# A change to a kernel

A Trainium2 kernel in raw Bass. Each change is traced through the code before it is run; then its result is given, and at the end why.

## The inputs

From the reference program:

~~~python
kernel_name = 'mk_xattn_seq_d2_seqx_r4_d5dc71'
~~~

The reference program's inputs, by name, type and shape:

~~~text
x: float32 [8, 512, 256]
ctx_1024: float32 [8, 512, 256]
L0_xattn_ln1_g: float32 [256]
L0_xattn_ln1_b: float32 [256]
L0_xattn_ln2_g: float32 [256]
L0_xattn_ln2_b: float32 [256]
L0_xattn_ln3_g: float32 [256]
L0_xattn_ln3_b: float32 [256]
L0_xattn_a1_wq: float32 [256, 256]
L0_xattn_a1_wk: float32 [256, 256]
L0_xattn_a1_wv: float32 [256, 256]
L0_xattn_a1_wo: float32 [256, 256]
L0_xattn_a1_bo: float32 [256]
L0_xattn_a2_wq: float32 [256, 256]
L0_xattn_a2_wk: float32 [256, 256]
L0_xattn_a2_wv: float32 [256, 256]
L0_xattn_a2_wo: float32 [256, 256]
L0_xattn_a2_bo: float32 [256]
L0_xattn_ff_w1: float32 [256, 2048]
L0_xattn_ff_b1: float32 [2048]
L0_xattn_ff_w2: float32 [1024, 256]
L0_xattn_ff_b2: float32 [256]
L0_xattn_d_q1: float32 [1]
L0_xattn_d_k1: float32 [1]
L0_xattn_d_v1: float32 [1]
L0_xattn_d_w1: float32 [1]
L0_xattn_d_q2: float32 [1]
L0_xattn_d_k2: float32 [1]
L0_xattn_d_v2: float32 [1]
L0_xattn_d_w2: float32 [1]
L1_xattn_sa_wq: float32 [256, 256]
L1_xattn_sa_bq: float32 [256]
L1_xattn_sa_wk: float32 [256, 256]
L1_xattn_sa_bk: float32 [256]
L1_xattn_sa_wv: float32 [256, 256]
L1_xattn_sa_bv: float32 [256]
L1_xattn_sa_wo: float32 [256, 256]
L1_xattn_sa_bo: float32 [256]
L1_xattn_ca_wq: float32 [256, 256]
L1_xattn_ca_bq: float32 [256]
L1_xattn_ca_wk: float32 [256, 256]
L1_xattn_ca_bk: float32 [256]
L1_xattn_ca_wv: float32 [256, 256]
L1_xattn_ca_bv: float32 [256]
L1_xattn_ca_wo: float32 [256, 256]
L1_xattn_ca_bo: float32 [256]
L1_xattn_ln1_g: float32 [256]
L1_xattn_ln1_b: float32 [256]
L1_xattn_ln2_g: float32 [256]
L1_xattn_ln2_b: float32 [256]
L1_xattn_ln3_g: float32 [256]
L1_xattn_ln3_b: float32 [256]
L1_xattn_router_w: float32 [256, 8]
L1_xattn_router_b: float32 [8]
L1_xattn_e_w1: float32 [8, 256, 1024]
L1_xattn_e_b1: float32 [8, 1024]
L1_xattn_e_w2: float32 [8, 1024, 256]
L1_xattn_e_b2: float32 [8, 256]
~~~

## The kernel

This version passes the check below. Parts that the changes do not touch are left out, as marked.

~~~python
import collections
from contextlib import ExitStack
import concourse.bass as bass
from concourse import mybir
ALU = mybir.AluOpType
ACT = mybir.ActivationFunctionType
AX = mybir.AxisListType
F32 = mybir.dt.float32
BF16 = mybir.dt.bfloat16
F16 = mybir.dt.float16
U32 = mybir.dt.uint32
I32 = mybir.dt.int32
P = 128
NBATCH, N, D, H = 8, 512, 256, 16
DH = D // H
KT = D // P
NT = N // P
HG = 4
NG = H // HG
SLOT = P // HG
FF = 4 * D
FT = FF // P
NE = 8
NTILES = NBATCH * NT
# ... lines 25 to 27 left out
WSLOTS = 4
# ... lines 29 to 35 left out
Q_PART = [0, 0, 1, 0, 2, 1]
K_PART = [0, 1, 0, 2, 0, 1]
PAIR_ROWS = DH * len(Q_PART)
SHIFT_ROWS = 3
UNITS = NG * NT * 2
# ... lines 41 to 46 left out
MEANS = {
    "S": "scores_filled", "M": "rowmax_found", "nb": "exp_bias_ready", "E": "probs_ready", "R": "rowsum_inverted",
    "Q": "probs_quantised", "T": "transposes_filled", "ev": "probs_t_ready", "AV": "quantised_sums_filled",
    "do": "quantised_out_drained", "A": "max_scores_filled", "am": "max_taken", "ms": "max_split", "MT": "max_turned",
    "mt": "max_rows_ready", "B": "shifted_scores_filled", "E2": "exp_ready", "AV2": "exact_sums_filled",
    "n1": "sums_turned_and_inverted", "n2": "sums_scaled", "n3": "exact_out_ready", "xT": "x_turned", "dT": "xT_ready",
    "cT": "ctx_turned", "dc": "cT_ready", "k": "k_filled", "dk": "k_drained", "q": "q_filled", "dq": "q_drained",
    "v": "v_filled", "dv": "v_rounded", "dV": "v_exact_ready", "y": "projection_filled", "dy": "residual_added",
    "g": "gate_filled", "dg": "gate_drained", "ge": "gelu_ready", "w": "value_filled", "dw": "product_ready",
# ... lines 56 to 60 left out
ON = {"PE": "S T AV A MT B AV2 xT cT k q v y g w z",
      "DVE": "M nb R ev am n1 n3 st dy dz ki qi vi dV dw",
      "ACT": "E do mt E2 dT dc dk dq dv dg ge",
      "POOL": "Q ms n2 rs xn gb bi spk spq",
# ... lines 65 to 92 stand in the diff
def due(kind, B, s):
    if kind in ("y", "dy"):
# ... lines 95 to 101 left out
        for which, m in line:
# ... lines 103 to 137 left out
def program_steps():
    room, part_line = rooms()
    steps = {}
    def step(kind, B, s, n, *behind):
        steps[(kind, B, s, n)] = [b for b in behind if b] + ([(kind, B, s, n - 1)] if n else [])
    def xn_left(kind, B, s):
        if (kind, B, s) not in room["xn"]:
# ... lines 145 to 148 left out
        if (B, s) not in room[name]:
# ... lines 150 to 155 left out
        which = name[0]
# ... lines 157 to 177 left out
    def project(B, s, which):
        a, stage = ("dc" if s in (1, 4) and which != "q" else "dT"), quant_before(B, s) if s < 2 else exact_before(B, s)
# ... lines 180 to 189 left out
        for m in range(KT):
# ... lines 191 to 201 left out
            if s >= 3:
                for i in range(3):
                    step("sp" + which, B, s, 3 * m + i, ("d" + which, B, s, m), i and ("sp" + which, B, s, 3 * m + i - 1))
                step("ps" + which, B, s, m, ("sp" + which, B, s, 3 * m + 2), stage and ("pk" + which, *stage, m))
                step("pk" + which, B, s, m, ("ps" + which, B, s, m), stage and ("B", *stage, 16 * m + 15))
        if s < 2:
# ... lines 208 to 218 stand in the diff
        return line[at - 1][1:] if at else None
    def exact_before(B, s):
# ... lines 221 to 226 left out
        return line[at - 1][1:] if at else None
    def quantised(B, s):
# ... lines 229 to 241 stand in the diff
                step("E", B, s, 2 * u + h, ("nb", B, s, u), 2 * u + h and ("E", B, s, 2 * u + h - 1), u >= 2 and ("Q", B, s, 2 * u - 4 + h))
# ... lines 243 to 257 stand in the diff
        same = lambda kind, n: ahead and ((kind, *ahead, n) if ahead[1] >= 3 else None)
        for n in range(NT * NG * HG):
            g = n // 16
            step("A", B, s, n, *([("pkk", B, s, n // 32), ("pkq", B, s, n // 32)] if n % 32 == 0 else []),
                 ("A", B, s, n - 1) if n else None, ("am", B, s, n - 2) if n >= 2 else tail("E", 2 * UNITS - 1))
            step("am", B, s, n, ("A", B, s, n), n % 16 == 0 and g >= 2 and ("ms", B, s, g - 2))
        for g in range(NG):
            step("ms", B, s, g, ("am", B, s, 16 * g + 15))
            step("MT", B, s, g, ("ms", B, s, g))
            step("mt", B, s, g, ("MT", B, s, g), g >= 2 and ("mr", B, s, g - 2))
# ... lines 268 to 283 stand in the diff
        turn(B, 0, [("xn", B, 0, 1)])
        for which in "kqv":
# ... lines 286 to 312 left out
        for which in "kqv":
# ... lines 314 to 324 left out
        norm(B, 5)
        step("ST", B, 5, 0, ("gb", B, 5, 1))
# ... lines 327 to 335 stand in the diff
    return (DRAINED_BY[kind], B, s, n // pieces_of(kind, s))
def program_order():
# ... lines 338 to 346 left out
    for e in steps:
        if not left[e]:
            waiting[ENGINE[e[0]]].append(e)
    free = dict.fromkeys(ON, 0.0)
# ... lines 351 to 355 left out
        kind, B, s, n = e
        best = None
        for bank in (7, 6):
# ... lines 359 to 367 left out
        kind, B, s, n = e
# ... lines 369 to 371 left out
    while len(order) < len(steps):
# ... lines 373 to 390 left out
        kind, B, s, n = e
        if kind in SERIAL_JOBS and n % pieces_of(kind, s) == 0:
            bank = bank_for(e)[0]
            held[bank] = e
            bank_of[e] = bank
        if kind in ("S", "A") and n == 0:
# ... lines 397 to 404 left out
        free[engine] = t + takes(*e)
        ended[e] = free[engine] + (LANDS[kind] if kind in LANDS else 0.0)
        order.append(e)
        for f in followers[e]:
            left[f] -= 1
            ready[f] = max(ready[f], ended[e] + (HOP if ENGINE[f[0]] != engine else 0.0))
            if not left[f]:
                waiting[ENGINE[f[0]]].append(f)
    return order, bank_of
def bank_table(order, bank_of):
    held, banks, waits_for = {}, {}, {}
# ... lines 416 to 426 stand in the diff
            mine = (5,)
        elif kind == "AV2" and i % NT == 0:
            mine = (6,)
        elif e in bank_of:
            mine = (bank_of[e],)
        else:
            continue
        waits_for[e] = [held[bank] if bank in held else None for bank in mine]
        for bank in mine:
# ... lines 436 to 440 left out
    for n, (kind, B, s, i) in enumerate(order):
        if kind in ("k", "q", "v"):
# ... lines 443 to 445 left out
        elif kind in ("g", "w"):
# ... lines 447 to 459 left out
def transformer(nc, scratch, x, ctx, w, mid, rows_in):
    ORDER, SERIAL_BANK = program_order()
    AT = {e: n for n, e in enumerate(ORDER)}
    NO, count = {}, collections.Counter()
    for e in ORDER:
        NO[e] = count[e[0]]
# ... lines 466 to 481 left out
    Q_STAGES = [(B, s) for kind, B, s, n in ORDER if kind == "S" and n == 0]
    X_STAGES = [(B, s) for kind, B, s, n in ORDER if kind == "A" and n == 0]
# ... lines 484 to 486 left out
    with ExitStack() as es:
        def sb(name, shape, dt):
            return es.enter_context(nc.sbuf_tensor(name, shape, dt))
# ... lines 490 to 496 stand in the diff
        cols = {n: sb("col_" + n, [P, KT], F32) for n in col_names}
        ffb1 = sb("ffb1", [P, 2 * FT], F32)
        step_in = sb("step_in", [P, 8], F32)
# ... lines 500 to 511 left out
        xn = sb("xn", [P, NT, D], F32)
        xT = sb("xT", [P, KT, N], F32)
        cT = sb("cT", [P, KT, N], F32)
# ... lines 515 to 521 left out
        qi = sb("qi", [P, KT, N], BF16)
# ... lines 523 to 525 left out
        kst = sb("kst", [P, H, N], BF16)
# ... lines 527 to 529 left out
        pq = sb("pq", [P, 2, 2, N], F16)
        big = sb("big", [P, 2 * HG * NT * N], BF16)
        probs_t = big[:, :].rearrange("p (b h j i) -> p b h j i", b=2, h=HG, j=NT)
# ... lines 533 to 540 stand in the diff
        rsum = sb("rsum", [P, 2, 2], F32)
        rinv = sb("rinv", [P, 2, 2], F32)
        rstep = sb("rstep", [P, 2, 2], F32)
        m32 = sb("m32", [P, 2, NT, HG], F32)
        m_res = sb("m_res", [P, 2, NT, HG], F32)
        mparts = sb("mparts", [P, 2, NT, HG, SHIFT_ROWS], BF16)
        mT = sb("mT", [HG * SHIFT_ROWS, 2, N], BF16)
# ... lines 548 to 556 stand in the diff
        s_ring = [sem(f"weight_piece_loaded{i}") for i in range(RING)]
        s_stored = sem("batch_stored")
# ... lines 559 to 563 left out
        SIG = {kind: sem(name) for kind, name in MEANS.items()}
        here = [0]
        def value_of(kind, B, s, n=0, part=None):
            per = PER[kind] if kind in PER else 1
            return per * NO[(kind, B, s, n)] + (per if part is None else part)
        def after(eng, kind, B, s, n=0, part=None):
            assert AT[(kind, B, s, n)] <= here[0], (ORDER[here[0]], kind, B, s, n)
            eng.wait_ge(SIG[kind], value_of(kind, B, s, n, part))
        def after_ordinal(eng, kind, n, part=None):
            if n >= 0:
                per = PER[kind] if kind in PER else 1
                eng.wait_ge(SIG[kind], per * n + (per if part is None else part))
        def bank_free(eng, e):
            seen = []
            for held in HELD[e]:
# ... lines 579 to 588 left out
                else:
                    after(eng, *drain_of(*held))
# ... lines 591 to 606 left out
        def piece(eng, B, s, kind, n):
            i = PIECE_OF[(B, s, kind, n)]
            eng.wait_ge(s_ring[i % RING], 16 * (i // RING) + 16)
            return wring[:, i % RING, :, :]
        def bank(e):
            kind, B, s, n = e
            return ps[:, BANKS[(kind, B, s, n - n % pieces_of(kind, s))][0], :]
        def causal(s):
# ... lines 615 to 624 stand in the diff
            def load_piece(i):
                B, s, kind, n = PIECE_KEYS[i]
# ... lines 627 to 632 left out
                elif kind in "gw":
                    c = (FF if kind == "g" else 0) + n * D
                    src = w["ff_w1"][:, c:c + D].rearrange("(k p) n -> p k n", p=P)
# ... lines 636 to 668 stand in the diff
            for at, e in enumerate(ORDER):
                here[0] = at
# ... lines 671 to 676 left out
                if kind == "LC":
                    xn_free(sp, e)
                    sp.dma_start(xn[:, :, :], ctx[B].rearrange("(t p) d -> p t d", p=P)).then_inc(s_c, 16)
                if kind in ("psk", "psq"):
# ... lines 681 to 683 left out
                    stage = before(X_STAGES, B, s)
                    if stage:
# ... lines 686 to 691 stand in the diff
                    sp.wait_ge(s_parts[slot % 2], 16 * (slot // 2) + 16)
                    stage = before(X_STAGES, B, s)
                    if stage:
# ... lines 695 to 700 left out
                if kind == "mr":
                    g = n
                    after(sp, "mt", B, s, g)
                    for h in range(HG):
                        sp.dma_start(qst[PAIR_ROWS:PAIR_ROWS + SHIFT_ROWS, HG * g + h, :],
                                     mT[SHIFT_ROWS * h:SHIFT_ROWS * (h + 1), g % 2, :]).then_inc(s_shift[g % 2], 16)
                if kind == "ST":
# ... lines 708 to 717 stand in the diff
            nc.gpsimd.memset(head_row[:, :], 1.0).then_inc(s_set, 1)
            nc.gpsimd.memset(eps[:, :], EPS).then_inc(s_set, 1)
# ... lines 720 to 728 stand in the diff
                                    base=0, pattern=[[-1, P]], channel_multiplier=1).then_inc(s_set, 1)
            nc.gpsimd.affine_select(out=hide_future_t[:, :], in_=hide_future_t[:, :], compare_op=ALU.is_ge, fill=MASKED,
                                    base=0, pattern=[[1, P]], channel_multiplier=-1).then_inc(s_set, 1)
# ... lines 732 to 742 stand in the diff
                if kind == "rs":
                    after(pool, "st", B, s, 1)
                    nc.gpsimd.tensor_tensor(ve[:, s, :], mv[:, s, :, 1], eps[:, :], ALU.add).then_inc(SIG["rs"], 1)
                    nc.gpsimd.tensor_scalar(minus_mean[:, s, :], mv[:, s, :, 0], -1.0, 0.0, ALU.mult, ALU.add).then_inc(SIG["rs"], 1)
                    pool.wait_ge(SIG["rs"], value_of("rs", B, s, 0, 1))
                    nc.gpsimd.tensor_tensor(rstd[:, s, :], ve[:, s, :], minus_half[:, :], ALU.pow).then_inc(SIG["rs"], 1)
                if kind == "xn":
# ... lines 750 to 752 left out
                    for t in (2 * n, 2 * n + 1):
                        src = X[:, B % 3, t, :]
# ... lines 755 to 760 stand in the diff
                if kind == "gb":
                    gain, bias = ("l1_ln1_g", "l1_ln1_b") if s == 4 else ("l1_ln2_g", "l1_ln2_b")
                    after(pool, "xn", B, s, n)
                    nc.gpsimd.tensor_tensor(two, two, row(gain), ALU.mult).then_inc(SIG["gb"], 1)
                    after(pool, "gb", B, s, n, 1)
                    nc.gpsimd.tensor_tensor(two, two, row(bias), ALU.add).then_inc(SIG["gb"], 1)
                if kind == "bi":
# ... lines 768 to 771 left out
                    nc.gpsimd.tensor_tensor(two, two, row(BIAS_ROW[s]), ALU.add).then_inc(SIG["bi"], 1)
                if kind == "Q":
                    u, h, i = n // 2, n % 2, NO[e] // 2
                    if h == 0:
                        after(pool, "R", B, s, u)
                        after_ordinal(pool, "Q", NO[e] - 3)
                        nc.gpsimd.tensor_tensor(rstep[:, u % 2, :], rinv[:, u % 2, :],
                                                inv_step[:, 4 * s + 3:4 * s + 4].broadcast_to([P, 2]), ALU.mult).then_inc(s_steps, 1)
                        pool.wait_ge(s_steps, i + 1)
                        after_ordinal(pool, "T", i - 2)
                    nc.gpsimd.tensor_scalar(pq[:, u % 2, h, :], probs[:, u % 2, h, :], rstep[:, u % 2, h:h + 1],
                                            HALF_ROUND, ALU.mult, ALU.add).then_inc(SIG["Q"], 1)
# ... lines 784 to 796 left out
                if kind == "ms":
# ... lines 798 to 801 left out
                    nc.gpsimd.tensor_copy(dst[:, :, :, 0], src).then_inc(SIG["ms"], 1)
                    pool.wait_ge(SIG["ms"], value_of("ms", B, s, g, 1))
                    nc.gpsimd.tensor_tensor(res, src, dst[:, :, :, 0], ALU.subtract).then_inc(SIG["ms"], 1)
                    pool.wait_ge(SIG["ms"], value_of("ms", B, s, g, 2))
                    nc.gpsimd.tensor_copy(dst[:, :, :, 1], res).then_inc(SIG["ms"], 1)
                    pool.wait_ge(SIG["ms"], value_of("ms", B, s, g, 3))
# ... lines 808 to 830 stand in the diff
                here[0] = at
                kind, B, s, n = e
                if kind == "st":
# ... lines 834 to 839 left out
                    for i in range(2):
                        nc.vector.bn_stats(bn6[:, s, 2 * n + i, :], X[:, B % 3, 2 * n + i, :]).then_inc(SIG["st"], 1)
                    for i in range(2):
                        after(dve, "st", B, s, n, i + 1)
                        nc.vector.bn_aggr(mv[:, s, 2 * n + i, :], bn6[:, s, 2 * n + i, :]).then_inc(SIG["st"], 1)
                if kind in ("dy", "dz"):
# ... lines 846 to 849 left out
                    nc.vector.tensor_tensor(two, bank(src), two, ALU.add).then_inc(SIG[kind], 1)
                if kind == "ki":
                    if n == 0:
                        after(dve, "dk", B, s, KT - 1)
                        stage = before(Q_STAGES, B, s)
                        if stage:
                            after(dve, "S", *stage, 2 * UNITS - 1)
                        nc.vector.tensor_scalar(kmask[:, 0, :, :], kf[:, :, :], -ROUND, QMAX, ALU.add, ALU.min).then_inc(SIG["ki"], 1)
# ... lines 858 to 862 left out
                if kind == "qi":
                    if n == 0:
                        after(dve, "dq", B, s, KT - 1)
                        stage = before(Q_STAGES, B, s)
                        if stage:
                            after(dve, "S", *stage, 2 * UNITS - 1)
                        nc.vector.tensor_scalar(qi[:, :, :], qf[:, :, :], -ROUND, QMAX, ALU.add, ALU.min).then_inc(SIG["qi"], 1)
                    else:
                        after(dve, "qi", B, s, 0)
                        nc.vector.tensor_scalar(qi[:, :, :], qi[:, :, :], QMIN, None, ALU.max).then_inc(SIG["qi"], 1)
                if kind == "vi":
                    if n == 0:
                        after(dve, "dv", B, s, 1)
                        nc.vector.tensor_scalar(xn[:, :, :], xn[:, :, :], -ROUND, QMAX, ALU.add, ALU.min).then_inc(SIG["vi"], 1)
                    else:
                        after(dve, "vi", B, s, 0)
                        stage = before(Q_STAGES, B, s)
# ... lines 880 to 882 left out
                        nc.vector.tensor_scalar(
                            v_int[:, :, :].rearrange("p t (i b d) -> p t i b d", b=2, d=SLOT)[:, :, :, p, DH * p:DH * (p + 1)],
                            xn[:, :, :].rearrange("p t (i b d) -> p t i b d", b=2, d=DH)[:, :, :, p, :], QMIN, None, ALU.max)\
                            .then_inc(SIG["vi"], 1)
                if kind == "dV":
                    src = ("v", B, s, 2 * n + 1)
                    after(dve, *src)
# ... lines 890 to 895 stand in the diff
                        bank(src).rearrange("p (t h d) -> p t h d", t=2, h=H),
                        row[:, :].rearrange("p (h d) -> p h d", h=H).unsqueeze(1).broadcast_to([P, 2, H, DH]), ALU.add)\
                        .then_inc(SIG["dV"], 1)
                if kind == "dw":
# ... lines 900 to 905 stand in the diff
                    after(dve, "S", B, s, 2 * n + 1)
                    a = BANKS[("S", B, s, 2 * n)][0]
                    nc.vector.tensor_reduce(nmax[:, n % 2, :], ps[:, a:a + 2, :], AX.X, ALU.max, negate=True).then_inc(SIG["M"], 1)
                if kind == "nb":
                    after(dve, "M", B, s, n)
                    nc.vector.tensor_scalar(nbias[:, n % 2, :], nmax[:, n % 2, :], sc[:, s:s + 1], None, ALU.mult).then_inc(SIG["nb"], 1)
                if kind == "R":
                    after(dve, "E", B, s, 2 * n + 1)
                    nc.vector.reciprocal(rinv[:, n % 2, :], rsum[:, n % 2, :]).then_inc(SIG["R"], 1)
                if kind == "ev":
# ... lines 916 to 919 left out
                    nc.vector.tensor_scalar(probs_t[:, g % 2, 2 * p:2 * p + 2, :, t * P:(t + 1) * P], PT,
                                            -HALF_ROUND, WMAX, ALU.add, ALU.min).then_inc(SIG["ev"], 1)
                if kind == "am":
                    after(dve, "A", B, s, n)
                    g, t, h = n // 16, n // HG % NT, n % HG
                    if n % 16 == 0:
                        after_ordinal(dve, "ms", n // 16 + NG * X_STAGES.index((B, s)) - 2)
                    width = (t + 1) * P if causal(s) else N
                    nc.vector.tensor_reduce(m32[:, g % 2, t, h:h + 1], bank(("A", B, s, n))[:, 0:width],
# ... lines 929 to 948 stand in the diff
                if kind == "dT":
                    src = ("xT", B, s, n)
                    after(act, *src)
                    if n == 0 and e in XT_BEFORE:
# ... lines 953 to 958 stand in the diff
                if kind == "dc":
                    src = ("cT", B, s, n)
# ... lines 961 to 964 left out
                    nc.scalar.activation(cT[:, n, :], bank(src), ACT.Identity).then_inc(SIG["dc"], 1)
                if kind in ("dk", "dq"):
# ... lines 967 to 970 left out
                    first = (kind, B, s, 0)
# ... lines 972 to 982 left out
                    else:
# ... lines 984 to 988 left out
                        nc.scalar.activation(parts[:, slot % 2, 0, :], bank(src), ACT.Identity, bias=bias).then_inc(SIG[kind], 1)
                if kind == "dv":
# ... lines 991 to 994 left out
                    nc.scalar.activation(xn[:, 2 * n:2 * n + 2, :].rearrange("p t d -> p (t d)"), bank(src), ACT.Copy,
                                         scale=inv_step[:, 4 * s + 2:4 * s + 3], bias=ROUND).then_inc(SIG["dv"], 1)
                if kind == "dg":
# ... lines 998 to 1001 left out
                    nc.scalar.activation(uT[:, n, :], bank(src), ACT.Identity, bias=ffb1[:, FT + n:FT + n + 1]).then_inc(SIG["dg"], 1)
                if kind == "ge":
                    after(act, "dg", B, 2, FT - 1)
                    for i in range(2):
                        part = uT[:, FT // 2 * i:FT // 2 * (i + 1), :]
                        nc.scalar.activation(part, part, ACT.Gelu).then_inc(SIG["ge"], 1)
                if kind == "do":
                    m = n
# ... lines 1010 to 1016 stand in the diff
                    if h == 0:
                        after(act, "nb", B, s, u)
                    after_ordinal(act, "Q", NO[e] - 4)
                    nc.scalar.activation(probs[:, u % 2, h, :], ps[:, BANKS[("S", B, s, n)][0], :], ACT.Exp,
                                         bias=nbias[:, u % 2, h:h + 1], scale=sc[:, s:s + 1],
                                         accum_out=rsum[:, u % 2, h:h + 1]).then_inc(SIG["E"], 1)
                if kind == "mt":
                    after(act, "MT", B, s, n)
                    i = NG * X_STAGES.index((B, s)) + n
                    if i >= 2:
                        act.wait_ge(s_shift[n % 2], 16 * HG * (i // 2))
                    nc.scalar.activation(mT[:, n % 2, :], bank(("MT", B, s, n)).bitcast(BF16)[0:HG * SHIFT_ROWS, 0:N],
                                         ACT.Copy).then_inc(SIG["mt"], 1)
                if kind == "E2":
# ... lines 1031 to 1039 left out
                    else:
                        last = nc.scalar.activation(ex[:, p, h, :, :], ps[:, a:b + 1, :], ACT.Exp, scale=SCALE)
                    last.then_inc(SIG["E2"], 1)
# ... lines 1043 to 1049 stand in the diff
                if kind in ("xT", "cT"):
                    if n == 0:
                        if kind == "cT":
                            pe.wait_ge(s_c, 16 * (NO[("LC", B, s, 0)] + 1))
# ... lines 1054 to 1064 left out
                if kind in ("k", "q", "v"):
                    from_ctx = s in (1, 4) and kind != "q"
                    src = cT if from_ctx else xT
                    wt = piece(pe, B, s, kind, 0)
# ... lines 1069 to 1076 left out
                    else:
                        m, k = n // KT, n % KT
# ... lines 1079 to 1099 stand in the diff
                    wt = piece(pe, B, 2, kind, f // 2)
                    if n == 0 and kind == "g":
                        after(pe, "dT", B, 2, KT - 1)
# ... lines 1103 to 1107 left out
                if kind == "z":
                    t, i = n // 4, n % 4
                    wt = piece(pe, B, 2, "z", i)
# ... lines 1111 to 1199 left out
def experts(nc, mid, rows_in, rows_out, w, out):
    with ExitStack() as es:
        def sb(name, shape, dt):
            return es.enter_context(nc.sbuf_tensor(name, shape, dt))
        def sem(name):
            return es.enter_context(nc.semaphore(name))
        xs = sb("moe_x", [P, NTILES, D], F32)
        acc = sb("acc", [P, NTILES, D], F32)
        xT = sb("moe_xT", [P, 2, KT, N], F32)
# ... lines 1209 to 1218 left out
        before = sb("before", [P, P], BF16)
# ... lines 1220 to 1235 left out
        wt = sb("wt", [P, 2, NTILES], F32)
# ... lines 1237 to 1244 left out
        first = sb("first", [P, NE], F32)
# ... lines 1246 to 1267 left out
        s_set = sem("moe_set")
# ... lines 1269 to 1281 left out
        s_w = [sem(f"expert_loaded{i}") for i in range(WSLOTS)]
# ... lines 1283 to 1657 left out
~~~

## The check

Each version is built for the chip and then run in the instruction-level simulator with its race detector on. The run must end, and the outputs must be finite and agree with the reference within bounds. A version can fail by a data race, a semaphore race, a deadlock, NaN or inf, wrong values, a read of memory that it has not written, or a refusal by the build. The simulator fills memory that was never written with NaN and refuses most reads of bytes that still belong to an earlier tile.

## Change 1, to the kernel above

~~~diff
--- before.py
+++ after.py
@@ -65,28 +65,34 @@
       "SP": "LX LC psk psq pkk pkq mr ST"}
 ENGINE = {kind: engine for engine, kinds in ON.items() for kind in kinds.split()}
 LANDS = {"LX": 2.5, "LC": 2.5, "psk": 2.2, "psq": 2.2, "pkk": 3.2, "pkq": 3.2, "mr": 2.4, "ST": 2.5}
-TAKES = {"S": 0.23, "M": 1.22, "nb": 0.21, "E": 0.98, "R": 0.17, "Q": 0.72, "T": 0.5, "ev": 0.69, "AV": 0.26, "do": 0.75,
-         "ms": 1.2, "MT": 0.3, "mt": 0.6, "mr": 0.25, "n1": 0.85, "n2": 1.1, "n3": 0.62,
-         "xT": 0.46, "dT": 0.77, "cT": 0.46, "dc": 0.66, "k": 0.86, "q": 0.86, "v": 0.86, "dv": 0.7, "dV": 0.7,
-         "ki": 0.8, "qi": 0.8, "vi": 0.9, "spk": 1.2, "spq": 1.2, "psk": 0.1, "psq": 0.1, "pkk": 0.5, "pkq": 0.5,
-         "dy": 0.7, "g": 0.86, "dg": 0.7, "ge": 8.0, "w": 0.86, "dw": 0.76, "z": 0.86, "dz": 0.7,
-         "bi": 1.2, "gb": 2.4, "ST": 0.1, "LX": 0.1, "LC": 0.1, "st": 1.25, "rs": 1.2, "xn": 1.15}
+TAKES = {"S": 0.33, "M": 1.22, "nb": 0.23, "E": 0.98, "R": 0.17, "Q": 0.72, "T": 0.7, "ev": 0.69, "AV": 0.4, "do": 0.69,
+         "ms": 1.2, "MT": 0.42, "mt": 0.6, "mr": 0.25, "n1": 1.0, "n2": 0.6, "n3": 0.71,
+         "xT": 0.75, "dT": 0.77, "cT": 0.45, "dc": 0.66, "k": 0.98, "q": 0.98, "v": 0.97, "dv": 0.7, "dV": 0.7,
+         "ki": 0.63, "qi": 0.55, "vi": 0.53, "spk": 0.97, "spq": 0.97, "psk": 0.1, "psq": 0.1, "pkk": 0.5, "pkq": 0.5,
+         "dy": 0.7, "g": 0.98, "dg": 0.7, "ge": 3.75, "w": 1.0, "dw": 0.76, "z": 1.0, "dz": 0.7,
+         "bi": 1.2, "gb": 2.6, "ST": 0.1, "LX": 0.1, "LC": 0.1, "st": 0.96, "rs": 1.36, "xn": 1.09}
 HOP = 0.08
+LONE = 4
+def s_pair(B, u):
+    lone = LONE if B else 0
+    return 0 if u < lone else (u - lone + (1 if lone else 0)) % 2
+def b_pair(n):
+    return 2 if n >= UNITS - 8 or n % 2 == 0 else 4
 def takes(kind, B, s, n):
     if kind == "y":
-        return 0.86
+        return 0.98
     if kind in ("dk", "dq"):
-        return 0.7 if s < 2 else 1.35
+        return 0.69 if s < 2 else 1.26
     if kind == "A":
-        return 0.24 if s == 4 else 0.1 + 0.055 * (n // HG % NT + 1)
+        return 0.31 if s == 4 else 0.13 + 0.062 * (n // HG % NT + 1)
     if kind == "am":
         return 0.69 if s == 4 else 0.16 + 0.132 * (n // HG % NT + 1)
     if kind == "B":
-        return 0.45 if s == 4 else (0.5, 0.3)[n // 4 % 2]
+        return 0.51 if s == 4 else (0.64, 0.44)[n // 4 % 2]
     if kind == "E2":
         return 1.04 if s == 4 else (1.12, 0.7)[n // 4 % 2]
     if kind == "AV2":
-        return 0.88 if s == 4 else 0.22 * (NT - n % NT)
+        return 0.94 if s == 4 else 0.3 * (NT - n % NT)
     return TAKES[kind]
 def section_of(s, B):
     return {0: 4 * B, 3: 4 * B + 5, 1: 4 * B + 2, 4: 4 * B + 7}[s]
@@ -208,11 +214,10 @@
             for n in range(3 if which == "k" else 2):
                 step(which + "i", B, s, n, ("d" + which, B, s, KT - 1), stage and ("S", *stage, 2 * UNITS - 1), n and (which + "i", B, s, n - 1))
     def output(B, s):
-        depth = KT if s < 2 else NG
-        for n in range(NT * depth // 2):
-            step("y", B, s, n, ("do", B, s, 1) if s < 2 else ("n3", B, s, NG - 1), n and ("y", B, s, n - 1))
+        for n in range(NT):
+            step("y", B, s, n, ("do", B, s, 1) if s < 2 else ("n3", B, s, KT - 1), n and ("y", B, s, n - 1))
         for n in range(2):
-            step("dy", B, s, n, ("y", B, s, (n + 1) * depth - 1), ("bi", B, s, n))
+            step("dy", B, s, n, ("y", B, s, (n + 1) * KT - 1), ("bi", B, s, n))
     def quant_before(B, s):
         line = sorted((section_of(z, b), b, z) for b in range(NBATCH) for z in (0, 1))
         at = line.index((section_of(s, B), B, s))
@@ -229,13 +234,17 @@
         ahead, last = other_kind_before(B, s), quant_before(B, s)
         tail = lambda kind, n: ahead and ((kind, *ahead, n) if ahead[1] >= 3 else None)
         for u in range(UNITS):
-            first = [("ki", B, s, 2), ("qi", B, s, 1), tail("am", NT * NG * HG - 1)] if u == 0 else [("S", B, s, 2 * u - 1)]
-            if u == 1:
-                first.append(tail("E2", UNITS - 1))
-            if u < 2 and ahead and ahead[1] < 3:
-                first.append(("E", *ahead, 2 * UNITS - 1))
+            mine = [v for v in range(u) if s_pair(B, v) == s_pair(B, u)]
             for h in range(2):
-                step("S", B, s, 2 * u + h, *first, h and ("S", B, s, 2 * u), u >= 2 and ("E", B, s, 2 * u - 4 + h))
+                if mine:
+                    free = ("E", B, s, 2 * mine[-1] + h)
+                elif ahead and ahead[1] < 3:
+                    free = ("E", *ahead, 2 * UNITS - 1)
+                elif s_pair(B, u) == 0:
+                    free = tail("am", NT * NG * HG - 2 + h)
+                else:
+                    free = tail("E2", UNITS - 1)
+                step("S", B, s, 2 * u + h, *((("ki", B, s, 2), ("qi", B, s, 1)) if u == 0 else ()), free)
             step("M", B, s, u, ("S", B, s, 2 * u + 1), u and ("M", B, s, u - 1))
             step("nb", B, s, u, ("M", B, s, u), u and ("nb", B, s, u - 1))
             for h in range(2):
@@ -243,15 +252,15 @@
             step("R", B, s, u, ("E", B, s, 2 * u + 1), u and ("R", B, s, u - 1))
             for h in range(2):
                 step("Q", B, s, 2 * u + h, ("R", B, s, u), 2 * u + h and ("Q", B, s, 2 * u + h - 1), u >= 2 and ("T", B, s, u - 2))
-            step("T", B, s, u, ("Q", B, s, 2 * u + 1), u >= 1 and ("ev", B, s, u - 1), u == 0 and tail("E2", UNITS - 1))
-            free = u % 8 == 0 and (("AV", B, s, NT * (u // 8 - 2) + NT - 1) if u >= 16 else tail("AV2", NT * NG - 1))
+            step("T", B, s, u, ("Q", B, s, 2 * u + 1), u >= 1 and ("ev", B, s, u - 1), u == 0 and tail("E2", UNITS - 9))
+            free = u % 8 == 0 and (("AV", B, s, NT * (u // 8 - 2) + NT - 1) if u >= 16 else tail("AV2", NT * NG - 3 + u // 4))
             step("ev", B, s, u, ("T", B, s, u), u and ("ev", B, s, u - 1), free or None)
         for n in range(NT * NG):
             g, j = n // NT, n % NT
             step("AV", B, s, n, ("ev", B, s, 8 * g + 7), ("vi", B, s, 2), n and ("AV", B, s, n - 1),
-                 n == 8 and ("do", B, s, 0), n == 0 and tail("E2", UNITS - 1))
+                 n == 8 and ("do", B, s, 0), n == 0 and tail("E2", UNITS - 9))
         for m in range(KT):
-            step("do", B, s, m, ("AV", B, s, 8 * m + 7), m == 0 and last and ("y", *last, 2 * NT // 2 * KT // 2 - 1))
+            step("do", B, s, m, ("AV", B, s, 8 * m + 7), m == 0 and last and ("y", *last, NT - 1))
     def exact(B, s):
         ahead, last = other_kind_before(B, s), exact_before(B, s)
         tail = lambda kind, n: ahead and ((kind, *ahead, n) if ahead[1] < 3 else None)
@@ -268,16 +277,17 @@
             step("mr", B, s, g, ("mt", B, s, g))
             for h in range(8):
                 n = 8 * g + h
-                step("B", B, s, n, ("mr", B, s, g), ("B", B, s, n - 1) if n else None,
-                     ("E2", B, s, n - 2) if n >= 2 else tail("do", 1) or same("E2", UNITS - 1))
+                mine = [v for v in range(n) if b_pair(v) == b_pair(n)]
+                step("B", B, s, n, ("mr", B, s, g), ("E2", B, s, mine[-1]) if mine else tail("do", 1) or same("E2", UNITS - 1))
                 step("E2", B, s, n, ("B", B, s, n), g and h % 4 == 0 and ("AV2", B, s, NT * (g - 1) + 2 * (h // 4) + 1))
             for j in range(NT):
                 n = NT * g + j
                 step("AV2", B, s, n, ("E2", B, s, 8 * g + 4 * (j // 2) + 3), ("dV", B, s, 1), n and ("AV2", B, s, n - 1),
                      j == 0 and g and ("n1", B, s, g - 1))
-            step("n1", B, s, g, ("AV2", B, s, NT * g + NT - 1), g >= 2 and ("n3", B, s, g - 2))
+            step("n1", B, s, g, ("AV2", B, s, NT * g + NT - 1), g >= 2 and ("n2", B, s, g - 2))
             step("n2", B, s, g, ("n1", B, s, g))
-            step("n3", B, s, g, ("n2", B, s, g), g == 0 and last and ("y", *last, NT * NG // 2 - 1))
+            if g % 2:
+                step("n3", B, s, g // 2, ("n2", B, s, g), g == 1 and last and ("y", *last, NT - 1))
     for B in range(NBATCH):
         step("LX", B, 0, 0, ("ST", B - 3, 5, 0) if B >= 3 else None)
         norm(B, 0)
@@ -327,9 +337,7 @@
     return steps
 SERIAL_JOBS = ("xT", "cT", "k", "q", "v", "y", "g", "w", "z", "MT")
 def pieces_of(kind, s):
-    if kind == "y":
-        return KT if s < 2 else NG
-    return {"k": KT, "q": KT, "v": 2, "g": KT, "w": KT, "z": 2 * NT}[kind] if kind in "kqvgwz" else 1
+    return {"y": KT, "k": KT, "q": KT, "v": 2, "g": KT, "w": KT, "z": 2 * NT}[kind] if kind in "kqvgwyz" else 1
 def drain_of(kind, B, s, n):
     if kind == "v":
         return ("dv" if s < 2 else "dV", B, s, n // 2)
@@ -416,11 +424,11 @@
     for e in order:
         kind, B, s, i = e
         if kind == "S":
-            mine = (i % 4,)
+            mine = (2 * s_pair(B, i // 2) + i % 2,)
         elif kind == "A":
             mine = (i % 2,)
         elif kind == "B":
-            mine = [(2, 3), (4, 5)][i % 2]
+            mine = (b_pair(i), b_pair(i) + 1)
         elif kind == "T":
             mine = (4,)
         elif kind == "AV" and i % (2 * NT) == 0:
@@ -490,7 +498,8 @@
         def sem(name):
             return es.enter_context(nc.semaphore(name))
         wring = sb("wring", [P, RING, 2, D], F32)
-        wo = {s: sb(f"wo_{s}", [P, NG, D], F32) for s in (3, 4)}
+        wo = {s: sb(f"wo_{s}", [P, KT, D], F32) for s in (3, 4)}
+        zero = sb("zero", [P, D], F32)
         rows = {n: sb("row_" + n, [P, D], F32) for n in
                 ("a1_bo", "a2_bo", "ff_b2", "sa_bv", "sa_bo", "ca_bv", "ca_bo", "l1_ln1_g", "l1_ln1_b", "l1_ln2_g", "l1_ln2_b")}
         col_names = ("ln1_g", "ln1_b", "ln2_g", "ln2_b", "ln3_g", "ln3_b", "sa_bq", "sa_bk", "ca_bq", "ca_bk")
@@ -533,8 +542,9 @@
         ex = big[:, :].bitcast(F32).rearrange("p (b h j i) -> p b h j i", b=2, h=HG, j=2)
         uT = sb("uT", [P, FT, N], F32)
         oTq = sb("oTq", [P, KT, N], F32)
-        oTx = sb("oTx", [P, NG, N], F32)
+        oTx = sb("oTx", [P, KT, N], F32)
         otr = sb("otr", [P, 2, N // SLOT, SLOT], F32)
+        opack = sb("opack", [P, 2, N // SLOT, SLOT], F32)
         sums = sb("sums", [P, 2, N // SLOT], F32)
         nmax = sb("nmax", [P, 2, 2], F32)
         nbias = sb("nbias", [P, 2, 2], F32)
@@ -548,9 +558,10 @@
         ps = es.enter_context(nc.psum_tensor("ps", [P, 8, N], F32))
         PT = ps[:, 4, :].bitcast(F16).rearrange("p (h j i) -> p h j i", h=2, j=NT)
         OUTQ, OUTX = ps[:, 5, :], ps[:, 6, :]
-        s_w = sem("weights_loaded")
+        s_w = sem("steps_and_first_gain_loaded")
+        s_rows = sem("rows_loaded")
+        s_rest = sem("all_constants_loaded")
         s_zeroed = sem("rows_zeroed")
-        s_wo = sem("last_projection_loaded")
         s_set = sem("constants_set")
         s_x = [sem(f"x_loaded{i}") for i in range(3)]
         s_c = sem("ctx_loaded")
@@ -615,10 +626,21 @@
             return s == 3
         def lo(s, jt):
             return jt * P if causal(s) else 0
-        NLOAD = HG + len(rows) + len(col_names) * KT + 1 + 8
-        CONSTS = 22
+        FIRST_COLS = ("ln1_g", "ln1_b")
+        NFIRST = 8 + len(FIRST_COLS) * KT
+        NREST = (len(col_names) - len(FIRST_COLS)) * KT + 1 + 2 * 2 * HG
+        CONSTS = 21
         ROWS_PER = BLOCKS * BLOCK // P
         FILLS = range(0, ROWS_PER, NG)
+        told = set()
+        def rows_loaded(eng):
+            if (eng, "rows") not in told:
+                told.add((eng, "rows"))
+                eng.wait_ge(s_rows, 16 * len(rows))
+        def rest_loaded(eng):
+            if (eng, "rest") not in told:
+                told.add((eng, "rest"))
+                eng.wait_ge(s_rest, 16 * NREST)
         block = es.enter_context(nc.Block())
         @block.sync
         def _(sp):
@@ -636,33 +658,35 @@
                 else:
                     src = w["ff_w2"][2 * n * P:2 * (n + 1) * P, :].rearrange("(f p) n -> p f n", p=P)
                 sp.dma_start(wring[:, i % RING, :, :], src).then_inc(s_ring[i % RING], 16)
-            def load_wo(s, n, loaded):
-                src = w[n].rearrange("(g h d) n -> h d g n", g=NG, h=HG)
+            def load_wo(s, n):
+                src = w[n].rearrange("(g p h d) n -> h p d g n", g=KT, p=2, h=HG)
                 for h in range(HG):
-                    sp.dma_start(wo[s][SLOT * h:SLOT * h + DH, :, :], src[h]).then_inc(loaded, 16)
+                    for p in range(2):
+                        r0 = SLOT * h + DH * p
+                        sp.dma_start(wo[s][r0:r0 + DH, :, :], src[h, p]).then_inc(s_rest, 16)
             def load_x(B):
                 if B >= 3:
                     sp.wait_ge(s_stored, 16 * (B - 2))
                 sp.dma_start(X[:, B % 3, :, :], x[B].rearrange("(t p) d -> p t d", p=P)).then_inc(s_x[B % 3], 16)
             load_x(0)
-            for i, n in enumerate(("d_q1", "d_k1", "d_v1", "d_w1", "d_q2", "d_k2", "d_v2", "d_w2")):
-                sp.dma_start(step_in[:, i:i + 1], w[n].rearrange("(a n) -> a n", a=1).broadcast_to([P, 1])).then_inc(s_w, 16)
-            for n in col_names:
-                for k in range(KT):
-                    sp.dma_start(cols[n][:, k:k + 1], w[n][k * P:(k + 1) * P].rearrange("(p a) -> p a", a=1)).then_inc(s_w, 16)
             for i in range(RING):
                 load_piece(i)
             for n, t in rows.items():
-                sp.dma_start(t[:, :], w[n].rearrange("(a n) -> a n", a=1).broadcast_to([P, D])).then_inc(s_w, 16)
-            sp.dma_start(ffb1[:, :], w["ff_b1"].rearrange("(f p) -> p f", p=P), allow_slow_non_contiguous=True).then_inc(s_w, 16)
-            sp.wait_ge(s_set, 2)
-            load_wo(3, "sa_wo", s_w)
+                sp.dma_start(t[:, :], w[n].rearrange("(a n) -> a n", a=1).broadcast_to([P, D])).then_inc(s_rows, 16)
+            for n in col_names:
+                if n not in FIRST_COLS:
+                    for k in range(KT):
+                        sp.dma_start(cols[n][:, k:k + 1], w[n][k * P:(k + 1) * P].rearrange("(p a) -> p a", a=1)).then_inc(s_rest, 16)
+            sp.dma_start(ffb1[:, :], w["ff_b1"].rearrange("(f p) -> p f", p=P), allow_slow_non_contiguous=True).then_inc(s_rest, 16)
+            load_wo(3, "sa_wo")
+            load_wo(4, "ca_wo")
             to = rows_in.rearrange("b r d -> (b r) d").rearrange("(p n) d -> p n d", p=P)
-            for i in FILLS:
-                n = min(NG, ROWS_PER - i)
-                sp.dma_start(to[:, i:i + n, :], wo[4][:, 0:n, :]).then_inc(s_zeroed, 16)
-            sp.wait_ge(s_zeroed, 16 * len(FILLS))
-            load_wo(4, "ca_wo", s_wo)
+            unfilled = list(FILLS)
+            def fill_some_rows():
+                if unfilled:
+                    i = unfilled.pop(0)
+                    n = min(NG, ROWS_PER - i)
+                    sp.dma_start(to[:, i:i + n, :], zero[:, :].unsqueeze(1).broadcast_to([P, n, D])).then_inc(s_zeroed, 16)
             freed = {}
             for i in range(RING, len(PIECES)):
                 freed.setdefault(AT[PIECES[i - RING][1]], []).append(i)
@@ -686,6 +710,7 @@
                         sp.wait_ge(s_stack[(which, n)], 96 * (X_STAGES.index(stage) + 1))
                     sp.dma_start(scratch["qk".index(which)][:, n * P:(n + 1) * P, :].rearrange("c p n -> p c n"), parts[:, slot % 2, :, :])\
                         .then_inc(s_parts[slot % 2], 16)
+                    fill_some_rows()
                 if kind in ("pkk", "pkq"):
                     which = kind[2]
                     slot = PARTS_NO[("d" + which, B, s, n)]
@@ -708,10 +733,10 @@
                     after(sp, "gb", B, 5, 1)
                     sp.dma_start(mid[B].rearrange("(t p) d -> p t d", p=P), X[:, B % 3, :, :]).then_inc(s_stored, 16)
             sp.wait_ge(s_stored, 16 * NBATCH)
+            sp.wait_ge(s_zeroed, 16 * len(FILLS))
         @block.gpsimd
         def _(pool):
-            for s in (3, 4):
-                nc.gpsimd.memset(wo[s][:, :, :], 0.0).then_inc(s_set, 1)
+            nc.gpsimd.memset(zero[:, :], 0.0).then_inc(s_set, 1)
             nc.gpsimd.memset(id32[:, :], 0.0).then_inc(s_set, 1)
             nc.gpsimd.memset(hide_future[:, :], 0.0).then_inc(s_set, 1)
             nc.gpsimd.memset(hide_future_t[:, :], 0.0).then_inc(s_set, 1)
@@ -720,9 +745,7 @@
             nc.gpsimd.memset(minus_half[:, :], -0.5).then_inc(s_set, 1)
             nc.gpsimd.memset(v_int[:, :, :], 0.0).then_inc(s_set, 1)
             nc.gpsimd.memset(v_f32[:, :, :], 0.0).then_inc(s_set, 1)
-            pool.wait_ge(s_set, 10)
-            nc.gpsimd.memset(kst[PAIR_ROWS:PAIR_ROWS + SHIFT_ROWS, :, :], 1.0).then_inc(s_set, 1)
-            pool.wait_ge(s_set, 11)
+            pool.wait_ge(s_set, 9)
             nc.gpsimd.affine_select(out=id32[:, :], in_=id32[:, :], compare_op=ALU.not_equal, fill=1.0,
                                     base=0, pattern=[[-1, P]], channel_multiplier=1).then_inc(s_set, 1)
             nc.gpsimd.affine_select(out=hide_future[:, :], in_=hide_future[:, :], compare_op=ALU.is_ge, fill=MASKED,
@@ -732,11 +755,10 @@
             nc.gpsimd.memset(v_f32[:, :, :].rearrange("p t (h d) -> p t h d", h=H)[:, :, :, DH:DH + 1], 1.0).then_inc(s_set, 1)
             nc.gpsimd.affine_select(out=head_row[:, :], in_=head_row[:, :], compare_op=ALU.is_ge, fill=0.0,
                                     base=0, pattern=[[-DH, 8]], channel_multiplier=1).then_inc(s_set, 1)
-            pool.wait_ge(s_set, 16)
+            pool.wait_ge(s_set, 14)
             nc.gpsimd.affine_select(out=head_row[:, :], in_=head_row[:, :], compare_op=ALU.is_ge, fill=0.0,
                                     base=DH - 1, pattern=[[DH, 8]], channel_multiplier=-1).then_inc(s_set, 1)
             pool.wait_ge(s_set, CONSTS)
-            pool.wait_ge(s_w, 16 * NLOAD)
             for at, e in enumerate(ORDER):
                 here[0] = at
                 kind, B, s, n = e
@@ -755,6 +777,7 @@
                         nc.gpsimd.tensor_scalar(xn[:, t, :] if s < 3 else src, src, minus_mean[:, s, t:t + 1], rstd[:, s, t:t + 1],
                                                 ALU.add, ALU.mult).then_inc(SIG["xn"], 1)
                 if kind in ("gb", "bi"):
+                    rows_loaded(pool)
                     two = X[:, B % 3, 2 * n:2 * n + 2, :]
                     def row(name):
                         return rows[name][:, :].unsqueeze(1).broadcast_to([P, 2, D])
@@ -808,23 +831,25 @@
                     nc.gpsimd.tensor_tensor(dst[:, :, :, 2], res, dst[:, :, :, 1], ALU.subtract).then_inc(SIG["ms"], 1)
                 if kind == "n2":
                     after(pool, "n1", B, s, n)
-                    o = otr[:, n % 2, :, :]
-                    nc.gpsimd.tensor_tensor(o, o, sums[:, n % 2, :].unsqueeze(2).broadcast_to([P, N // SLOT, SLOT]), ALU.mult)\
+                    after_ordinal(pool, "n3", NO[e] // 2 - 2)
+                    nc.gpsimd.tensor_tensor(opack[:, n // 2 % 2, :, DH * (n % 2):DH * (n % 2 + 1)], otr[:, n % 2, :, 0:DH],
+                                            sums[:, n % 2, :].unsqueeze(2).broadcast_to([P, N // SLOT, DH]), ALU.mult)\
                         .then_inc(SIG["n2"], 1)
         @block.vector
         def _(dve):
-            dve.wait_ge(s_set, 17)
+            nc.vector.memset(kst[PAIR_ROWS:PAIR_ROWS + SHIFT_ROWS, :, :], 1.0).then_inc(s_set, 1)
+            dve.wait_ge(s_set, 16)
             nc.vector.tensor_copy(id16[:, :], id32[:, :])
             nc.vector.tensor_copy(idb[:, :], id32[:, :])
             for p in range(2):
                 last = nc.vector.tensor_reduce(parity[:, p:p + 1], head_row[:, p::2], AX.X, ALU.add)
             last.then_inc(s_set, 1)
-            dve.wait_ge(s_w, 16 * NLOAD)
+            dve.wait_ge(s_w, 16 * NFIRST)
             nc.vector.reciprocal(inv_step[:, :], step_in[:, :])
             steps = step_in[:, :].rearrange("p (a n) -> p a n", a=2)
             nc.vector.tensor_tensor(sc[:, 0:2], steps[:, :, 0], steps[:, :, 1], ALU.mult).then_inc(s_set, 1)
             nc.vector.tensor_tensor(sc[:, 2:4], steps[:, :, 2], steps[:, :, 3], ALU.mult).then_inc(s_set, 1)
-            dve.wait_ge(s_set, 20)
+            dve.wait_ge(s_set, 19)
             nc.vector.tensor_scalar(sc[:, 0:2], sc[:, 0:2], SCALE, None, ALU.mult).then_inc(s_set, 2)
             dve.wait_ge(s_set, CONSTS)
             for at, e in enumerate(ORDER):
@@ -890,6 +915,7 @@
                     stage = before(X_STAGES, B, s)
                     if stage and n == 0:
                         after(dve, "AV2", *stage, NT * NG - 1)
+                    rows_loaded(dve)
                     row = rows["sa_bv" if s == 3 else "ca_bv"]
                     nc.vector.tensor_tensor(
                         v_f32[:, 2 * n:2 * n + 2, :].rearrange("p t (h d) -> p t h d", h=H)[:, :, :, 0:DH],
@@ -900,6 +926,7 @@
                     src = ("w", B, 2, KT * n + KT - 1)
                     after(dve, *src)
                     after(dve, "ge", B, 2, 0, n // (FT // 2) + 1)
+                    rest_loaded(dve)
                     nc.vector.scalar_tensor_tensor(out=uT[:, n, :], in0=bank(src), scalar=ffb1[:, n:n + 1],
                                                    in1=uT[:, n, :], op0=ALU.add, op1=ALU.mult).then_inc(SIG["dw"], 1)
                 if kind == "M":
@@ -929,20 +956,25 @@
                                             AX.X, ALU.max, negate=True).then_inc(SIG["am"], 1)
                 if kind == "n1":
                     after(dve, "AV2", B, s, NT * n + NT - 1)
-                    after_ordinal(dve, "n3", NO[e] - 2)
+                    after_ordinal(dve, "n2", NO[e] - 2)
                     nc.vector.transpose(otr[:, n % 2, :, :].rearrange("p b d -> p (b d)"), OUTX).then_inc(SIG["n1"], 1)
                     dve.wait_ge(SIG["n1"], value_of("n1", B, s, n, 1))
                     nc.vector.reciprocal(sums[:, n % 2, :], otr[:, n % 2, :, DH]).then_inc(SIG["n1"], 1)
                 if kind == "n3":
-                    after(dve, "n2", B, s, n)
+                    after(dve, "n2", B, s, 2 * n + 1)
                     stage = before(X_STAGES, B, s)
                     if stage and n == 0:
-                        after(dve, "y", *stage, NT * NG // 2 - 1)
-                    nc.vector.transpose(oTx[:, n, :], otr[:, n % 2, :, :].rearrange("p b d -> p (b d)")).then_inc(SIG["n3"], 1)
+                        after(dve, "y", *stage, NT - 1)
+                    nc.vector.transpose(oTx[:, n, :], opack[:, n % 2, :, :].rearrange("p b d -> p (b d)")).then_inc(SIG["n3"], 1)
         @block.scalar
         def _(act):
+            for i, n in enumerate(("d_q1", "d_k1", "d_v1", "d_w1", "d_q2", "d_k2", "d_v2", "d_w2")):
+                act.dma_start(step_in[:, i:i + 1], w[n].rearrange("(a n) -> a n", a=1).broadcast_to([P, 1])).then_inc(s_w, 16)
+            for n in FIRST_COLS:
+                for k in range(KT):
+                    act.dma_start(cols[n][:, k:k + 1], w[n][k * P:(k + 1) * P].rearrange("(p a) -> p a", a=1)).then_inc(s_w, 16)
             act.wait_ge(s_set, CONSTS)
-            act.wait_ge(s_w, 16 * NLOAD)
+            act.wait_ge(s_w, 16 * NFIRST)
             for at, e in enumerate(ORDER):
                 here[0] = at
                 kind, B, s, n = e
@@ -953,6 +985,8 @@
                         _, B0, s0, _ = XT_BEFORE[e]
                         after(act, XT_DONE[s0][0], B0, s0, XT_DONE[s0][1])
                     kw = {}
+                    if s > 0:
+                        rest_loaded(act)
                     if s < 3:
                         kw = dict(scale=cols[f"ln{s + 1}_g"][:, n:n + 1], bias=cols[f"ln{s + 1}_b"][:, n:n + 1])
                     nc.scalar.activation(xT[:, n, :], bank(src), ACT.Identity, **kw).then_inc(SIG["dT"], 1)
@@ -1010,7 +1044,7 @@
                     after(act, "AV", B, s, 2 * NT * m + 2 * NT - 1)
                     stage = before(Q_STAGES, B, s)
                     if stage and m == 0:
-                        after(act, "y", *stage, NT * KT // 2 - 1)
+                        after(act, "y", *stage, NT - 1)
                     nc.scalar.activation(oTq[:, m, :], OUTQ, ACT.Identity, scale=sc[:, 2 + s:3 + s]).then_inc(SIG["do"], 1)
                 if kind == "E":
                     u, h = n // 2, n % 2
@@ -1043,7 +1077,6 @@
         @block.tensor
         def _(pe):
             pe.wait_ge(s_set, CONSTS)
-            pe.wait_ge(s_w, 16 * NLOAD)
             for at, e in enumerate(ORDER):
                 here[0] = at
                 kind, B, s, n = e
@@ -1079,21 +1112,18 @@
                         last = nc.tensor.matmul(bank(e), wt[:, k, m * P:(m + 1) * P], src[:, k, :], start=(k == 0), stop=(k == KT - 1))
                     last.then_inc(SIG[kind], 1)
                 if kind == "y":
-                    depth = pieces_of("y", s)
                     if n == 0:
                         if s < 2:
                             after(pe, "do", B, s, 1)
                         else:
-                            after(pe, "n3", B, s, NG - 1)
-                            if s == 4:
-                                pe.wait_ge(s_wo, 16 * HG)
+                            after(pe, "n3", B, s, KT - 1)
+                            rest_loaded(pe)
                     wt, src = (piece(pe, B, s, "y", 0), oTq) if s < 2 else (wo[s], oTx)
-                    if n % depth == 0:
+                    if n % KT == 0:
                         bank_free(pe, e)
-                    for i in range(2 * n, 2 * n + 2):
-                        t, k = i // depth, i % depth
-                        last = nc.tensor.matmul(bank(e)[:, t % 2 * D:(t % 2 + 1) * D], src[:, k, t * P:(t + 1) * P], wt[:, k, :],
-                                                start=(k == 0), stop=(k == depth - 1))
+                    for k in range(KT):
+                        last = nc.tensor.matmul(bank(e)[:, n % 2 * D:(n % 2 + 1) * D], src[:, k, n * P:(n + 1) * P], wt[:, k, :],
+                                                start=(k == 0), stop=(k == KT - 1))
                     last.then_inc(SIG["y"], 1)
                 if kind in ("g", "w"):
                     f, k = n // KT, n % KT
~~~

### Trace

1. The diff in order:
- Cost table, `s_pair`, `b_pair`, `takes`: schedule and PSUM pairs.
- `output`, `y`, `dy`: KT pieces per job.
- `S`, `T`, `ev`, `AV`, `do` edges.
- `B`, `n1`, `n2`, `n3` edges; `n3` now once per two groups.
- `pieces_of`, `bank_table`: banks 0-5.
- `wo`, `oTx` shrink to KT; `zero`, `opack` are new.
- `s_w` split into `s_w`, `s_rows`, `s_rest`; `s_wo` removed.
- `CONSTS` 22 to 21; counts and the helpers `rows_loaded`, `rest_loaded`.
- SP loads and `fill_some_rows`.
- Pool setup: two `wo` memsets become one of `zero`; the `kst` memset leaves; waits become 9 and 14.
- Pool `n2`; DVE setup gains the `kst` memset; DVE `n1`, `n3`; ACT issues the first loads; PE `y`.

2. Banks for S. With `LONE = 4`, B=0 gives u=0,1,2 pairs 0,1,0. For B=1, u=0..3 give pair 0, u=4 gives (0+1)%2 = 1, u=31 gives 28%2 = 0. `bank_table` puts h into bank `2 * pair + h`. Does u=1 in B=1 overwrite scores not yet read? `mine[-1]` is u=0, so its edge is E 0+h, the reader of that same bank. After an exact stage, pair 0 follows `am` 62+h, whose A sat in bank h. The edges agree with the banks.

3. Banks for B. n=0,1,2 give 2,4,2; n=23 gives 4; n=24..31 give 2. `UNITS - 9` = 23 is the last user of banks 4 and 5, so T (bank 4) and AV (bank 5) may follow E2 23. The bodies of `bank_free` and of the S and B branches are partly left out; the printed table at least records the changed banks.

4. `ev` edge: u=0 waits for AV2 13, u=8 for AV2 15. The E2 edge of AV2 ties j=0,1 to the first half of `ex` and j=2,3 to the second. `probs_t` half 0 therefore frees at 13 and half 1 at 15. The wait in the DVE branch is left out, so nothing is concluded from it.

5. Packed output. `n2` writes `opack[:, n // 2 % 2, :, 16*(n%2) : ...+16]`. Groups 0 and 1 fill 32 columns of slot 0, groups 2 and 3 slot 1. `n3` n=0 waits for n2 1, n=1 for n2 3, so every column is written. Is slot 0 overwritten early? `after_ordinal(pool, "n3", NO[e] // 2 - 2)`: ordinal 4 waits for n3 ordinal 0, which read slot 0. `otr` and `sums` are now last read by n2, and n1 waits for n2 ordinal -2. Both close.

6. Weight rows. Row ((g*2+p)*4+h)*16+d goes to partition 32h+16p+d, slab g. The transpose of `opack` puts column 16p+d of head h at that partition. All 128 partitions of `wo` are loaded, so the removed zero fill is not needed. `y` n=0..3 uses two k slabs each, into half n%2 of the bank; `dy` n waits for 2n+1. The first y of a stage follows n3 KT-1 = 1, and the next stage's n3 waits for y 3.

7. DMA counts. `NFIRST` = 8 + 2*2 = 12; ACT issues 8 + 4. `NREST` = 8*2 + 1 + 16 = 33; SP issues 16 + 1 + 8 + 8 = 33. `s_rows` gets 11 loads. Each wait takes the full total, as the Trainium skill's DMA page requires for completion. ACT's dT at s=0 needs only `ln1` columns; later stages call `rest_loaded`. Pool `gb`/`bi` and DVE `dV` call `rows_loaded`; `dw` and y at s>=3 call `rest_loaded`. Pool reads `inv_step` after CONSTS, which follows DVE's wait on `s_w`.

8. `zero` to DRAM: Pool memsets it first; the fill runs after a psk or psq step, which hangs on drains made by ACT after CONSTS. Ordered. There are 64 psk/psq steps; the number of `FILLS` depends on lines left out.

9. Constants semaphore, total. Pool before its first wait: `zero`, `id32`, `hide_future`, `hide_future_t`, `head_row`, `eps`, `minus_half`, `v_int`, `v_f32` = 9. Then three selects, the `v_f32` ones column and the first `head_row` select = 14, the second select = 15. DVE: `kst` = 1, parity 1, two `sc` products, then 2. Sum: 15+1+1+2+2 = 21 = CONSTS. DVE's wait of 16 needs all 15 Pool increments and the `kst` one. DVE's 19 is also the full sum at that point. These close.

10. Do Pool's own waits close? `nc.vector.memset(kst[...], 1.0).then_inc(s_set, 1)` is DVE's first instruction, with no wait before it, on the same semaphore. `pool.wait_ge(s_set, 9)` can be met by nine Pool increments, or by eight and the DVE one. In the second case the `v_f32` memset has not signalled when the wait passes, and the later ones-column memset writes the same bytes. The earlier code had `kst` on Pool, waited 10 and then 11, and no DVE increment came before 17, so each count had one meaning.

11. The second: `pool.wait_ge(s_set, 14)` guards the second in-place `head_row` select. With DVE's increment, 13 Pool increments suffice, so the first `head_row` select, the 14th, may be unfinished. The Trainium skill's GPSIMD page says that consecutive Pool instructions are no barrier between cores and asks for a wait on the producer's completion. Here each core would touch its own partitions, so values may come out right, yet the semaphore does not prove the order. Could DVE be held back until Pool passes 14? Nothing stands before its memset; its first wait is after it. Duration (8192 elements per partition) may delay the increment but orders nothing.

12. Weighing. Banks, packing, weight layout and load counts hold as printed. The fault met first lies in setup: Pool's thresholds 9 and 14 leave out the unordered DVE increment on `s_set`, so different increments can meet them. The accesses behind them could also be reported as a data race, but the ambiguous wait is the cause. The forecast is a semaphore race on `s_set`.

Verdict before the run: it fails with a semaphore race (chance of passing: 14 in 100).

### Result

The version failed with a semaphore race.

~~~text
SemaphoreRace: Pool (I-1617) waits for semaphore $104 constants_set >= 9, which can be met by Pool (I-1605) (incremented it to 1), Pool (I-1606) (incremented it to 2), DVE (I-7109) (incremented it to 3), Pool (I-1607) (incremented it to 4), Pool (I-1608) (incremented it to 5), Pool (I-1609) (incremented it to 6), Pool (I-1610) (incremented it to 7), Pool (I-1611) (incremented it to 8), Pool (I-1612) (incremented it to 9) and also by Pool (I-1605) (incremented it to 1), Pool (I-1606) (incremented it to 2), Pool (I-1607) (incremented it to 4), Pool (I-1608) (incremented it to 5), Pool (I-1609) (incremented it to 6), Pool (I-1610) (incremented it to 7), Pool (I-1611) (incremented it to 8), Pool (I-1612) (incremented it to 9), Pool (I-1613) (incremented it to 10): on hardware the wait may pass after either.
~~~

## Trying a fix

Step 10 found this: Pool (I-1617) is the `pool.wait_ge(s_set, 9)`, DVE (I-7109) is the `kst` memset, here the third increment, and Pool (I-1613) supplies the tenth. The repair must order that increment behind both Pool waits, step 11's 14 included.

~~~diff
--- before.py
+++ after.py
@@ -838,6 +838,6 @@
         @block.vector
         def _(dve):
+            dve.wait_ge(s_set, 15)
             nc.vector.memset(kst[PAIR_ROWS:PAIR_ROWS + SHIFT_ROWS, :, :], 1.0).then_inc(s_set, 1)
-            dve.wait_ge(s_set, 16)
             nc.vector.tensor_copy(id16[:, :], id32[:, :])
             nc.vector.tensor_copy(idb[:, :], id32[:, :])
~~~

Pool's fifteenth increment follows its waits for 9 and 14, and DVE now signals only after all fifteen, so each threshold has one set of increments. The `kst` memset makes 16, parity 17, the two products 19 and the last step 21, so 19 and `CONSTS` stay. No deadlock arises, since Pool's early waits need Pool alone. The remaining risk is a later fault in the left-out bank or drain waits that this early race hid. Chance of passing: 83 in 100.

The patched version passed the check.

The run confirms that the build accepts the patch and that the race is gone in the simulator; it was not run on a chip. The patch cures the fault: DVE's increment now follows Pool's fifteenth. It gives up the overlap of the `kst` memset with Pool's setup. "The repair must order that increment behind both Pool waits" is too strong: Pool thresholds of 10 and 15 would count it too.

## Why change 1 failed

The rule comes from the message: different sets of increments must not be able to satisfy one wait. An increment that a wait leaves out is safe when it is ordered after that wait, or after the increments that the wait counted. DVE's first increment had neither order.

In the starting kernel, program order on Pool and `dve.wait_ge(s_set, 17)` supplied it.

On a chip the wait really can pass early. Whether data suffers is unclear: the guarded Pool instructions appear to keep each core on its own partitions, and the GPSIMD page's stale read concerns a different core.

The trace in hindsight. Step 10 decided it, and step 9's counts recount correctly: 9, 14 and 15 on Pool, 21 in total. Step 11's second ambiguous threshold, 14, follows from the code but is not named by the message; in the patched version DVE's first increment comes after that wait too.

Steps 3, 4 and 8 leaned in part on left-out lines (`bank_free`, the `ev` branch, the length of `FILLS`). The failing result does not settle them; the patched version keeps those parts unchanged and passes, which settles them for the simulator. Step 11's doubt about actual values stays open.

To carry over. When an instruction moved to, or added on, another engine increments a shared counting semaphore, check each threshold, not only the last, for whether that increment can stand in for one the wait is meant to cover; a correct final total does not show this.
